# A change to a kernel

A Trainium2 kernel in raw Bass. Each change is traced through the code before it is run; then its result is given, and at the end why.

## The inputs

From the reference program:

~~~python
kernel_name = 'mk_cond_resid_d4_seqx_r8_c07b4d'
~~~

The reference program's inputs, by name, type and shape:

~~~text
x: float32 [32, 32, 256]
itok_B_1_198: int32 [32]
itok_B_0_6: int32 [32]
itok_Bx257_0_4111: int32 [32, 257]
itok_B_37_3939: int32 [32]
itok_B_0_15: int32 [32]
L0_cond_weights: float32 [200, 32, 32]
L1_cond_W: float32 [256, 256]
L1_cond_A: float32 [8, 16, 256]
L1_cond_Bm: float32 [8, 256, 16]
L1_cond_scalings: float32 [8]
L2_cond_Wq: float32 [256, 256]
L2_cond_Wk: float32 [128, 256]
L2_cond_Wv: float32 [128, 256]
L2_cond_Wo: float32 [256, 256]
L2_cond_q_norm_scale: float32 [32]
L2_cond_k_norm_scale: float32 [32]
L2_cond_k_blocks: float32 [4112, 4, 16, 32]
L2_cond_v_blocks: float32 [4112, 4, 16, 32]
L3_cond_W: float32 [16, 256, 256]
L3_cond_b: float32 [16, 256]
~~~

## The kernel

This version passes the check below. Parts that the changes do not touch are left out, as marked.

~~~python
from contextlib import ExitStack
import numpy as np
import concourse.bass as bass
from concourse import mybir
from concourse.alu_op_type import AluOpType as ALU
ACT = mybir.ActivationFunctionType
AX = mybir.AxisListType
F32 = mybir.dt.float32
BF16 = mybir.dt.bfloat16
I32 = mybir.dt.int32
P = 128
B, T, D = 32, 32, 256
KC = D // P
B4 = P // T
NT = B // B4
H, G, HD = 8, 4, 32
GS = H // G
KV = G * HD
BLOCK, WINDOW, NBLK = 16, 128, 257
SLOTS = 257
NPOOL = 16 * NBLK
SCALE = float(D) ** -0.5
EPS = 1e-6
THETA = 10000.0
ADAPTERS, RANK = 8, 16
EXPERTS = 16
WB = 11
KEYS = WB * BLOCK
KB = KEYS - P
BP, BT_ = P // BLOCK, WB - P // BLOCK
NU = 3
SEQS = (11, 11, 10)
PU = tuple(s * WB for s in SEQS)
UCOL = (0, PU[0], PU[0] + PU[1])
FLAT = B * WB
UNIT_OF = [b // SEQS[0] for b in range(B)]
NW = 3
NWI = B * NW
ROWS = NWI * BLOCK
NONE = 2000
PAIRS = B // 2
NE = 16
LAST = WINDOW + BLOCK - 2
BIG = 1e30
TWO_PI_HI = 6.28125
TWO_PI_MID = 0.0019350051879882812
TWO_PI_LO = 2 * np.pi - TWO_PI_HI - TWO_PI_MID
ROUND = 12582912.0
PI_SAFE = 3.1415925
EARLY = ("unit_seq", "unit_blk", "unit_row", "wr_seq", "wr_blk", "wr_row", "in_tile", "quad", "inv")
# ... lines 51 to 88 left out
def program(nc, x, cond, adapter_idx, table, kv_lens, expert_ids, W0, W1, A1, B1, s1, Wq, Wk, Wv, Wo, q_norm, k_norm,
# ... lines 90 to 92 left out
    def sb(name, shape, dt=F32):
        return ctx.enter_context(nc.sbuf_tensor(name, shape, dt))
    def sem(name):
        return ctx.enter_context(nc.semaphore(name))
    with ctx:
        wr_rows = nc.dram_tensor("wr_rows", [ROWS, 2 * KV], F32).ap()
        wr_blocks = wr_rows.rearrange("(p o) c -> p (o c)", o=BLOCK)
        kv_rows = nc.dram_tensor("kv_rows", [NU, P, BLOCK * 2 * KV], F32).ap()
        mask_rows = nc.dram_tensor("mask_rows", [P, KEYS + LAST], BF16).ap()
        cst = sb("cst", [P, cols.width])
        def C(name, parts=P, a=0, b=None):
            lo, hi = cols.at[name]
            return cst[0:parts, lo + a:(hi if b is None else lo + b)]
        ident = C("ident")
        ones = sb("ones", [P, P])
        eps = sb("eps", [P, 1])
        warm = sb("warm", [P, 2])
        natQ = sb("natQ", [P, 2 * 4 * D])
        nat = natQ[:, :].rearrange("p (c m d) -> p c m d", c=2, m=4)
        QT = natQ[:, :].rearrange("p (n b c) -> p n b c", n=NT, b=B4)
        natA = sb("natA", [P, D])
        natB = sb("natB", [P, KC, P])
        AT = sb("AT", [P, KC, P])
        BT = sb("BT", [P, D])
        WoT = sb("WoT", [P, GS, D])
        BKV = natA
# ... lines 119 to 134 left out
        S = kvn_m[:, 0:2 * 4 * KEYS].rearrange("p (i u j r) -> p i u j r", i=2, u=2, j=2)
# ... lines 136 to 140 left out
        PTA = x1_m[:, 0:2 * 4 * P].rearrange("p (i j u r) -> p i j u r", i=2, j=2, u=2)
        PTB = x1_m[:, 2 * 4 * P:2 * 4 * P + 2 * 2 * P].rearrange("p (i u r) -> p i u r", i=2, u=2)
# ... lines 143 to 145 left out
        be = [xaT[:, n * D:(n + 1) * D] for n in range(4)] + [natA[:, :], natB[:, :, :].rearrange("p c o -> p (c o)"),
                                                              AT[:, :, :].rearrange("p c o -> p (c o)"), BT[:, :]]
# ... lines 148 to 160 left out
        CH = BLOCK * 2 * KV
        blkp = [sb(f"blkp{u}", [P, CH]) for u in range(NU)]
        by_o = [t[:, :].rearrange("p (o k c) -> p o k c", o=BLOCK, k=2) for t in blkp]
        blkw = blkp[2]
        We = lambda b: blkp[(0, 2)[b % NE // 8]][:, (b % 8) * KC * D:(b % 8 + 1) * KC * D].rearrange("p (c o) -> p c o", c=KC)
        We4 = lambda g: blkp[(0, 2)[g % B4 // 2]][:, g % 2 * B4 * KC * D:(g % 2 + 1) * B4 * KC * D] \
            .rearrange("p (b c o) -> p b c o", b=B4, c=KC)
        kt_m = sb("kt_m", [P, B * KEYS])
        vm_m = sb("vm_m", [P, B * P])
        vt_m = sb("vt_m", [P, B * P])
        KT = kt_m[:, :].rearrange("p (b r) -> p b r", b=B)
        Vm = vm_m[:, :].rearrange("p (b c) -> p b c", b=B)
        Vt = vt_m[:, :].rearrange("p (b i c) -> p b i c", b=PAIRS, i=2)
        RAW = BLOCK * KV
        mask_m = sb("mask_m", [P, B * KEYS // 2])
        mask = mask_m[:, :].bitcast(BF16).rearrange("p (b r) -> p b r", b=B)
# ... lines 177 to 212 left out
        eid_i = sb("eid_i", [P, NT], I32)
# ... lines 214 to 220 left out
        bank = [ctx.enter_context(nc.psum_tensor(f"bank{i}", [P, 512], F32)) for i in range(8)]
# ... lines 222 to 231 left out
        s_perm = {i: sem(f"blocks_permuted{i[0]}{i[1]}") for i in raw}
# ... lines 233 to 239 left out
        s_l0, s_x1A = sem("mix_done"), sem("x1_kept")
# ... lines 241 to 244 left out
        s_an, s_ar, s_tr, s_rt = sem("angles_ready"), sem("angles_reduced"), sem("trig_ready"), sem("rotation_ready")
        s_kss, s_krt, s_qss, s_qrt, s_nstep, s_kready, s_qready = (sem(n) for n in (
            "k_sums_ready", "k_roots_ready", "q_sums_ready", "q_roots_ready", "norm_step", "k_ready", "q_ready"))
        s_span, s_spanm, s_spanw, s_shift, s_mask = (sem(n) for n in (
            "span_squared", "span_mask_ready", "span_mask_written", "shifts_ready", "masks_loaded"))
        s_vz = sem("v_tails_zeroed")
        s_vo, s_v = [sem(f"values_out{u}") for u in range(NU)], [sem(f"values_back{u}") for u in range(NU)]
        s_kt, s_ktk = sem("k_turned"), sem("k_turned_kept")
# ... lines 253 to 255 left out
        s_wo, s_x3, s_l3, s_res = sem("wo_done"), sem("x3_kept"), sem("layer3_done"), sem("result_ready")
        s_we = [sem(f"experts_loaded{i}") for i in range(NE // B4)]
        s_wx = sem("residual_added")
        s_be = [sem(f"expert_bias_loaded{i}") for i in range(2)]
        s_out = [sem(f"output_written{i}") for i in range(2)]
        turned_mix = xaT[0:T, :].rearrange("c (d n q) -> c n q d", n=NT, q=B4)
        mix_part = lambda h, q: (mix[T * q:T * q + T, 4 * h:4 * h + 4, T * q:T * q + T], turned_mix[:, 4 * h:4 * h + 4, q, :])
# ... lines 263 to 266 left out
        def permutation(i):
            u, kv = i
            n = P if u < NU else NWI
            dst = blkp[u] if u < NU else blkw
            return dst[0:n, :].rearrange("p (o k g d) -> p k g o d", o=BLOCK, k=2, g=G)[:, kv, :, :, :], \
                raw[i][0:n, :].rearrange("p (g o d) -> p g o d", g=G, o=BLOCK)
        MIX_DVE, MIX_ACT = ((0, 0), (0, 1), (0, 2), (1, 0), (1, 1)), ((0, 3), (1, 2), (1, 3))
        KT_BANK = (3, 4, 0, 7, 3, 4, 7, 0, 7, 0, 7, 7)
        KT_FREE = (0, 0, 0, 0, 1, 2, 4, 3, 7, 8, 9, 11)
        Q_BANK = (1, 2, 1, 2)
        QT_BANK = (5, 6)
        QT_STEP = {1: 4, 2: 5, 3: 6, 4: 7}
        KT_STEP = {0: (6, 7), 1: (8, 9), 2: (10,), 3: (11,)}
        L1_BANK = (5, 6)
        TURN, PV, PROJECT, LAYER3 = 1, 2, 4, 4
        ADD_X, KEEP_O, KEEP_X3, RESULT = 3, 4, 5, 6
# ... lines 283 to 288 left out
        def _(sp):
# ... lines 290 to 301 left out
            sp.dma_start(adp_i[:, :], adapter_idx.partition_broadcast(P)).then_inc(s_adp, 16)
            sp.dma_start(scal[:, :], s1.unsqueeze(1).broadcast_to([ADAPTERS, RANK])).then_inc(s_adp, 16)
            sp.dma_start(ids_i[:, :], expert_ids.partition_broadcast(P)).then_inc(s_ids, 16)
            for j, w in enumerate((q_norm, k_norm)):
                sp.dma_start(ns[:, j, 0, :], w.partition_broadcast(P)).then_inc(s_norms, 16)
            sp.dma_start(nat[:, :, 1, :], Wq.rearrange("(c p) d -> p c d", p=P)).then_inc(s_qw, 16)
            sp.dma_start(nat[:, :, 3, :], Wo.rearrange("(c p) d -> p c d", p=P)).then_inc(s_wo_l, 16)
            sp.wait_ge(s_spanm, 1)
            sp.dma_start(mask_rows, span_m[:, :]).then_inc(s_spanw, 16)
            sp.wait_ge(s_spanw, 16)
            sp.wait_ge(s_shift, 1)
            def load_mask(b):
                x = sp.value_load(shift_i[0:1, b:b + 1], min_val=0, max_val=LAST)
                sp.dma_start(mask[:, b, :], mask_rows[:, bass.ds(x, KEYS)]).then_inc(s_mask, 16)
            for b in range(8):
                load_mask(b)
            for kv in range(2):
                sp.wait_ge(s_perm[NU, kv], 1)
            sp.dma_start(wr_blocks, blkw[0:NWI, :]).then_inc(s_base, 16)
            for b in range(8, B):
                load_mask(b)
            sp.wait_ge(s_ids, 16)
            def expert(b):
                if b < NE:
                    if b % 8 == 0:
                        u = (0, 2)[b // 8]
                        sp.wait_ge(s_kt, 4 * (u + 1))
                        sp.wait_ge(s_vo[u], 16)
                else:
                    sp.wait_ge(s_l3, (b - NE) // B4 + 1)
                e = sp.value_load(ids_i[0:1, b:b + 1], min_val=0, max_val=EXPERTS - 1)
                sp.dma_start(We(b), W3[bass.ds(e, 1), :, :].rearrange("e (c p) o -> p (e c) o", p=P)) \
                    .then_inc(s_we[b % NE // B4], 16)
            def values_out(u):
                sp.wait_ge(s_patch[u], 16)
                sp.dma_start(kv_rows[u], blkp[u][:, :]).then_inc(s_vo[u], 16)
            def values_back(u):
                sp.wait_ge(s_vo[u], 16)
                if u == 0:
                    sp.wait_ge(s_vz, 2)
                    for i in ((0, 0), (0, 1)):
                        sp.wait_ge(s_perm[i], 1)
                b0, b1 = SEQS[0] * u, SEQS[0] * u + SEQS[u]
                src = kv_rows[u][0:PU[u], :].rearrange("(b j) (o k c) -> (j o) b k c", j=WB, o=BLOCK, k=2)[:, :, 1, :]
                for i in range(2):
                    b = b0 + (b0 + i) % 2
                    main, tail, lo = (KB, 0, KB) if i else (0, P, 0)
                    sp.dma_start(Vm[:, b:b1:2, :], src[main:main + P, b - b0::2, :]).then_inc(s_v[u], 16)
                    sp.dma_start(Vt[lo:lo + KB, b // 2:(b1 - 1 - i) // 2 + 1, i, :], src[tail:tail + KB, b - b0::2, :]).then_inc(s_v[u], 16)
            values_out(0)
            values_back(0)
            values_out(1)
            for b in range(4):
                expert(b)
            values_back(1)
            values_out(2)
            for b in range(4, 8):
                expert(b)
            values_back(2)
            for b in range(8, NE):
                expert(b)
            nxt = NE
# ... lines 364 to 373 left out
        def _(pool):
            ptt = pool.tensor_tensor
            steps = [0]
            def link(ins):
                steps[0] += 1
                ins.then_inc(s_ps, 1)
                pool.wait_ge(s_ps, steps[0])
# ... lines 381 to 387 left out
            def of_tokens(dst, src, add):
                link(ptt(sel8[:, :, :], src.rearrange("p (n b) -> p n b", b=B4), C("quad").unsqueeze(1).broadcast_to([P, NT, B4]), ALU.mult))
                link(ptt(sel8[:, :, 0:2], sel8[:, :, 0:2], sel8[:, :, 2:4], ALU.add))
                link(ptt(dst[:, :].unsqueeze(2), sel8[:, :, 0:1], sel8[:, :, 1:2], ALU.add))
                if add is not None:
                    link(ptt(dst[:, :], dst[:, :], add.broadcast_to([P, NT]), ALU.add))
# ... lines 394 to 396 left out
            ptt(ang[:, :, 0, :], pos[:, :].unsqueeze(2).broadcast_to([P, NT, HD // 2]),
                C("inv").unsqueeze(1).broadcast_to([P, NT, HD // 2]), ALU.mult).then_inc(s_an, 1)
            pool.wait_ge(s_tidx, 1)
            table_1 = table.rearrange("b s -> (b s)").unsqueeze(1)
            for u in (NU, 0, 1, 2):
                n = P
                pool.indirect_dma_start(out=tab_i[0:n, u:u + 1], out_offset=None, in_=table_1,
                                        in_offset=bass.IndirectOffsetOnAxis(ap=tidx_i[0:n, u:u + 1], axis=0)).then_inc(s_tab[u], 16)
            def load_blocks(i):
                u, kv = i
                n = P
                pool.wait_ge(s_tab[u], 16)
                pool.indirect_dma_start(out=raw[i][0:n, :], out_offset=None, in_=(pool_k, pool_v)[kv],
                                        in_offset=bass.IndirectOffsetOnAxis(ap=tab_i[0:n, u:u + 1], axis=0)).then_inc(s_raw[i], 16)
            pool.wait_ge(s_mixt, 1)
            for i in ((NU, 0), (NU, 1), (0, 0), (0, 1), (1, 0), (1, 1)):
                load_blocks(i)
            pool.wait_ge(s_l0, 4)
            load_blocks((2, 0))
            pool.wait_ge(s_vz, 1)
            load_blocks((2, 1))
            pool.wait_ge(s_wo_l, 16)
            for oc in range(KC):
                pool.tensor_copy(wo_s[:, oc, :].rearrange("p (s g d) -> p g s d", s=GS, g=G),
                                 nat[:, oc, 3, :].rearrange("p (g s d) -> p g s d", g=G, s=GS)).then_inc(s_wop, 1)
            pool.wait_ge(s_idf, 1)
            of_tokens(eid, idf[:, :], None)
            pool.sem_inc(s_eid, 1)
            pool.wait_ge(s_rowi, B4)
            pool.wait_ge(s_base, 16)
            for n in range(NT):
                if n % 4 == 0:
                    pool.wait_ge(s_kready, n // 4 + 1)
                    pool.wait_ge(s_vk, n // 4 + 1)
                pool.indirect_dma_start(out=wr_rows, out_offset=bass.IndirectOffsetOnAxis(ap=row_i[:, n:n + 1], axis=0),
                                        in_=kvn[:, n, :], in_offset=None, bounds_check=ROWS - 1, oob_is_err=False).then_inc(s_new, 16)
            pool.wait_ge(s_new, 16 * NT)
            pool.wait_ge(s_pidx, 1)
            for u in range(NU):
                for kv in range(2):
                    pool.wait_ge(s_perm[u, kv], 1)
                pool.indirect_dma_start(out=blkp[u][:, :], out_offset=None, in_=wr_blocks,
                                        in_offset=bass.IndirectOffsetOnAxis(ap=patch_i[:, u:u + 1], axis=0),
                                        bounds_check=NWI - 1, oob_is_err=False).then_inc(s_patch[u], 16)
            pool.wait_ge(s_eidi, 1)
            pool.wait_ge(s_l1, 4)
            for n in range(NT):
                pool.indirect_dma_start(out=be[n], out_offset=None, in_=b3,
                                        in_offset=bass.IndirectOffsetOnAxis(ap=eid_i[:, n:n + 1], axis=0)).then_inc(s_be[n // 4], 16)
            for p in range(PAIRS - 1):
                pool.wait_ge(s_ri, p + 1)
                e_ = pr[:, p % 2, :, :].rearrange("p u r -> p (u r)").rearrange("p (i r) -> p i r", i=4)
                pool.tensor_tensor(e_, e_, ri[:, p % 2, :].unsqueeze(2).broadcast_to([P, 4, KEYS]),
                                   ALU.mult).then_inc(s_pn, 1)
        @block.scalar
        def _(act):
            act.dma_start(cst[:, cols.early:], consts[:, cols.early:]).then_inc(s_cst, 16)
            act.dma_start(nat[:, :, 0, :], W1.rearrange("(c p) d -> p c d", p=P)).then_inc(s_w1, 16)
            act.wait_ge(s_set, 2)
            act.activation(warm[:, 0:1], eps[:, 0:1], ACT.Sin)
            act.wait_ge(s_cst, 16)
            act.activation(span[:, :], C("iota"), ACT.Square, bias=C("half")).then_inc(s_span, 1)
            square = lambda j: bank[j][:, :].rearrange("p (c o) -> p c o", c=2)
            act.wait_ge(s_kvT, 1)
# ... lines 461 to 463 left out
            for h, q in MIX_ACT:
                dst, src = mix_part(h, q)
                act.copy(dst, src).then_inc(s_mixA, 1)
            act.wait_ge(s_w1T, 1)
            act.copy(W1T, square(0)).then_inc(s_w1Tk, 1)
# ... lines 469 to 474 left out
            def keep_x1(h):
                for c in range(KC):
                    act.wait_ge(s_l0, 2 * h + c + 1)
                    act.copy(x1T[:, c, 512 * h:512 * h + 512], bank[(5, 6, 4, 3)[2 * h + c]][:, :]).then_inc(s_x1A, 1)
            def permute(i):
                dst, src = permutation(i)
                act.wait_ge(s_raw[i], 16)
                if i[0] == 2:
                    act.wait_ge(s_base, 16)
                act.copy(dst, src).then_inc(s_perm[i], 1)
            def keep_k(i):
                act.wait_ge(s_kp, i + 1)
                b_ = bank[1 + i][:, :].rearrange("p (t c) -> p t c", t=4)
                if i == 0:
                    act.wait_ge(s_perm[NU, 0], 1)
                act.activation(ksq[:, 4 * i:4 * i + 4, :], b_, ACT.Square).then_inc(s_kk, 1)
                act.copy(kvn[:, 4 * i:4 * i + 4, 0:KV], b_).then_inc(s_kk, 1)
            def keep_v(i):
                act.wait_ge(s_vp, i + 1)
                act.copy(kvn[:, 4 * i:4 * i + 4, KV:2 * KV], bank[3 + i][:, :].rearrange("p (t c) -> p t c", t=4)).then_inc(s_vk, 1)
            def root_k(h):
                act.wait_ge(s_kss, h + 1)
                act.activation(rstdk[:, 4 * h:4 * h + 4, :], ssk[:, 4 * h:4 * h + 4, :], ACT.Sqrt,
                               bias=eps[:, 0:1], scale=1.0 / HD).then_inc(s_krt, 1)
            def keep_qn(t):
                act.wait_ge(s_qp, t + 1)
                if t == 0:
                    act.wait_ge(s_woT, 1)
                b_ = bank[Q_BANK[t]][:, :].rearrange("p (j c) -> p j c", j=2)
                act.copy(qn[:, 2 * t:2 * t + 2, :], b_).then_inc(s_qk, 1)
                if t >= 2:
                    act.wait_ge(s_qss, t - 1)
                else:
                    act.wait_ge(s_kss, 2)
                    act.wait_ge(s_kready, 2)
                act.activation(q_sq(t).rearrange("p n h e -> p n (h e)"), b_, ACT.Square).then_inc(s_qk, 1)
            def root_q(h):
                act.wait_ge(s_qss, h + 1)
                act.activation(rstd[:, 2 * h:2 * h + 2, :], ssq[:, 2 * h:2 * h + 2, :], ACT.Sqrt,
                               bias=eps[:, 0:1], scale=1.0 / HD).then_inc(s_qrt, 1)
            def keep_qt(t, b_):
                act.wait_ge(s_qtr, t + 1 if t >= B4 else t // 2 * 2 + 2)
                act.copy(QT[:, t, :, :].rearrange("p b (s t) -> p s b t", s=GS),
                         b_.rearrange("p (s b t) -> p s b t", s=GS, b=B4)).then_inc(s_qt, 1)
            def keep_x2(k):
                act.wait_ge(s_l1, k + 1)
                act.copy(x2T[:, k % 2, 512 * (k // 2):512 * (k // 2) + 512], bank[L1_BANK[k % 2]][:, :]).then_inc(s_x2, 1)
            def keep_kt(c):
                u = c // 4
                act.wait_ge(s_kt, c + 1)
                dst = kt_m[:, SEQS[0] * u * KEYS:SEQS[0] * u * KEYS + PU[u] * BLOCK].rearrange("p (j o) -> p j o", o=BLOCK)
                act.copy(dst[:, :, 4 * (c % 4):4 * (c % 4) + 4],
                         bank[KT_BANK[c]][:, :].rearrange("p (o j) -> p j o", o=4)[:, 0:PU[u], :]).then_inc(s_ktk, 1)
            keep_x1(0)
            keep_x1(1)
# ... lines 530 to 543 left out
            permute((0, 1))
            keep_k(1)
            root_k(1)
            permute((1, 0))
            keep_v(1)
            act.wait_ge(s_woT, 1)
            act.copy(WoT[:, :, :], square(0)).then_inc(s_woTk, 1)
            permute((1, 1))
            keep_x2(0)
            keep_x2(1)
            keep_qn(0)
            root_q(0)
            keep_qn(1)
            root_q(1)
            permute((2, 1))
            keep_x2(2)
            keep_x2(3)
            keep_qn(2)
            act.wait_ge(s_perm[2, 1], 1)
            act.activation(vt_m[:, 0:RAW], ones[:, 0:1].broadcast_to([P, RAW]), ACT.Copy, scale=0.0).then_inc(s_vz, 1)
            root_q(2)
            keep_qn(3)
            root_q(3)
            act.activation(warm[:, 1:2], eps[:, 0:1], ACT.Exp)
            for c in range(6):
                if c == 0:
                    act.wait_ge(s_perm[1, 0], 1)
                    act.wait_ge(s_perm[1, 1], 1)
                keep_kt(c)
                if c == 3:
                    for t in range(2):
                        keep_qt(t, bank[QT_BANK[0]][:, t * D:t * D + D])
            for t in range(2):
                keep_qt(2 + t, bank[QT_BANK[1]][:, t * D:t * D + D])
            for n in range(PAIRS + TURN):
                if n < PAIRS:
                    for u in range(2):
# ... lines 581 to 585 left out
                            act.activation(pr_seq(n % 2, u, j), S[:, n % 2, u, j, :], ACT.Exp,
                                           bias=nb[:, n % 2, 2 * u + j:2 * u + j + 1], scale=-1.0,
                                           accum_out=rs[:, n % 2, 2 * u + j:2 * u + j + 1]).then_inc(s_exp, 1)
                for c in KT_STEP.get(n, ()):
                    keep_kt(c)
                p = n - TURN
                if 0 <= p < PAIRS:
                    act.wait_ge(s_pt, 2 * p + 1)
# ... lines 594 to 597 left out
                    act.copy(PTB[:, p % 2, :, :], bank[1][:, 0:2 * P].rearrange("p (u r) -> p u r", u=2)).then_inc(s_ptb, 1)
                    if n in QT_STEP:
                        keep_qt(QT_STEP[n], bank[1][:, D:2 * D])
        @block.vector
        def _(dve):
            ix = [0]
            def step(ins):
                ix[0] += 1
                ins.then_inc(s_ix, 1)
                dve.wait_ge(s_ix, ix[0])
            def side(ins):
                ix[0] += 1
                ins.then_inc(s_ix, 1)
            def settle():
                dve.wait_ge(s_ix, ix[0])
# ... lines 613 to 674 left out
            def scale_down(h):
                dve.wait_ge(s_xa, h + 1)
                if h == 0:
                    dve.wait_ge(s_am, 1)
                    dve.wait_ge(s_mix, 5)
                    dve.wait_ge(s_mixA, 3)
                tt(xaT[:, 512 * h:512 * h + 512].rearrange("p (b t) -> p b t", t=T),
                   bank[5 + h][:, :].rearrange("p (b t) -> p b t", t=T),
                   amask[:, 16 * h:16 * h + 16].unsqueeze(2).broadcast_to([P, 16, T]), ALU.mult).then_inc(s_xas, 1)
            def permute(i):
                dst, src = permutation(i)
                dve.wait_ge(s_raw[i], 16)
                if i[0] == 2:
                    dve.wait_ge(s_base, 16)
                cp(dst, src).then_inc(s_perm[i], 1)
            def rotations(j):
                for k in range(2):
                    for hf in range(2):
                        e = slice(HD // 2 * hf, HD // 2 * hf + HD // 2)
                        tt(rot[:, j, k, :, e], trig[:, :, 1 - k, :],
                           ns[:, j, k, e].unsqueeze(1).broadcast_to([P, NT, HD // 2]), ALU.mult).then_inc(s_rt, 1)
# ... lines 696 to 701 left out
            CNT = FLAT + NWI
# ... lines 703 to 724 left out
            def nlink(ins):
                nstep[0] += 1
                ins.then_inc(s_nstep, 1)
                dve.wait_ge(s_nstep, nstep[0])
# ... lines 729 to 733 left out
                def sums():
                    dve.wait_ge(kept, 2 * i + 2)
                    red(ss[:, tiles, :], sq, AX.X, ALU.add).then_inc(ready, 1)
                def scale():
                    dve.wait_ge(rooted, i + 1)
                    nlink(dve.reciprocal(rr[:, tiles, :], rr[:, tiles, :]))
                    nlink(tt(heads, heads, rr[:, tiles, :].unsqueeze(3).broadcast_to(whole), ALU.mult))
                def turn():
                    nstep[0] += 1
                    tt(cosp, heads, table_of(0), ALU.mult).then_inc(s_nstep, 1)
                    nlink(tt(sinp, heads, table_of(1), ALU.mult))
                def add():
                    nstep[0] += 2
                    tt(heads[:, :, :, e0], cosp[:, :, :, e0], sinp[:, :, :, e1], ALU.add).then_inc(s_nstep, 1)
                    tt(heads[:, :, :, e1], cosp[:, :, :, e1], sinp[:, :, :, e0], ALU.add).then_inc(s_nstep, 1)
                    dve.wait_ge(s_nstep, nstep[0])
                    dve.sem_inc(done, 1)
# ... lines 751 to 766 left out
            dve.wait_ge(s_eid, 1)
            cp(eid_i[:, :], eid[:, :]).then_inc(s_eidi, 1)
            rotations(0)
            permute((2, 0))
            dve.wait_ge(s_rt, 8)
            for i in range(4):
                for piece in q_part[i]:
                    piece()
            for n in range(PAIRS + RESULT):
                if n < PAIRS:
                    if n == 0:
                        dve.wait_ge(s_mask, 16 * B)
                        dve.wait_ge(s_new, 16 * NT)
                    if n >= 2:
                        dve.wait_ge(s_exp, 4 * (n - 1))
                    dve.wait_ge(s_sc, n + 1)
                    for u in range(2):
# ... lines 784 to 794 left out
                if 1 <= n <= PAIRS:
# ... lines 796 to 798 left out
                    if p == PAIRS - 1:
                        dve.wait_ge(s_ri, PAIRS)
                        dve.wait_ge(s_pn, PAIRS - 1)
                        e_ = pr[:, p % 2, :, :].rearrange("p u r -> p (u r)").rearrange("p (i r) -> p i r", i=4)
                        tt(e_, e_, ri[:, p % 2, :].unsqueeze(2).broadcast_to([P, 4, KEYS]), ALU.mult).then_inc(s_pn, 1)
                g = group_at(n, RESULT)
                if g is not None:
                    dve.wait_ge(s_l3, g + 1)
                    dve.wait_ge(s_be[g // 4], 64)
                    if g >= 2:
                        dve.wait_ge(s_out[g % 2], 16 * (g // 2))
                    tt(res[:, g % 2, :], bank[7][:, D:2 * D], be[g], ALU.add).then_inc(s_res, 1)
                g = group_at(n, KEEP_O)
                if g is not None:
                    dve.wait_ge(s_pv, 2 * g + 2)
                    if g >= 2:
                        dve.wait_ge(s_wo, g - 1)
                    cp(oT[:, g % 2, :, :, :].rearrange("p b s t -> p b (s t)"),
                       bank[0][:, 0:D].rearrange("p (b c) -> p b c", b=B4)).then_inc(s_ot, 1)
                g = group_at(n, ADD_X)
                if g is not None:
                    dve.wait_ge(s_we[g % B4], 16 * B4 * (g // B4 + 1))
                    for kc in range(KC):
                        w_ = We4(g)[:, :, kc, kc * P:(kc + 1) * P]
                        tt(w_, w_, ident.unsqueeze(1).broadcast_to([P, B4, P]), ALU.add).then_inc(s_wx, 1)
        @block.tensor
        def _(pe):
            mm, tr = pe.matmul, pe.transpose
            def turn_square(j, src, m):
                for kc in range(KC):
                    for oc in range(KC):
                        c0 = kc * D + oc * P
                        i_ = tr(bank[j][:, c0:c0 + P], src[:, oc, m, kc * P:(kc + 1) * P], ident)
                return i_
            def mix_down(h):
                pe.wait_ge(s_mix, (3, 5)[h])
                pe.wait_ge(s_mixA, (1, 3)[h])
                pe.wait_ge(s_x, 32)
                if h == 1:
                    pe.wait_ge(s_aTk, 2)
                for c in range(KC):
                    for t in range(4):
                        i_ = mm(bank[(5, 6, 4, 3)[2 * h + c]][:, t * P:(t + 1) * P], xin[:, 4 * h + t, c * P:(c + 1) * P],
                                mix[:, 4 * h + t, :], start=True, stop=True)
                    i_.then_inc(s_l0, 1)
            def down(h):
                pe.wait_ge(s_x1A, 2 * (h + 1))
                for kc in range(KC):
                    i_ = mm(bank[5 + h][:, :], AT[:, kc, :], x1T[:, kc, 512 * h:512 * h + 512], start=(kc == 0), stop=(kc == KC - 1))
                i_.then_inc(s_xa, 1)
# ... lines 849 to 862 left out
            def layer1(k):
                oc, h = k % 2, k // 2
                if k == 0:
                    pe.wait_ge(s_w1Tk, 1)
                    pe.wait_ge(s_aTk, 2)
                if k >= 2:
                    pe.wait_ge(s_x2, k - 1)
                o = bank[L1_BANK[k % 2]]
                for kc in range(KC):
                    mm(o[:, :], W1T[:, kc, oc * P:(oc + 1) * P], x1T[:, kc, 512 * h:512 * h + 512], start=(kc == 0), stop=False)
                mm(o[:, :], BT[:, oc * P:(oc + 1) * P], xaT[:, 512 * h:512 * h + 512], start=False, stop=True).then_inc(s_l1, 1)
# ... lines 874 to 887 left out
            def turn_q(t, b_):
                pe.wait_ge(s_qready, t // 2 + 1)
                for c in range(GS):
                    i_ = tr(b_[:, c * P:c * P + P], qn[:, t, c * KV:(c + 1) * KV], ident)
                i_.then_inc(s_qtr, 1)
            def turn_k(c):
                u = c // 4
                if c % 4 == 0:
                    pe.wait_ge(s_patch[u], 16)
                if c < 2:
                    pe.wait_ge(s_vk, c + 1)
                elif c == 2:
                    pe.wait_ge(s_woTk, 1)
                elif c == 3:
                    pe.wait_ge(s_qTk, 2)
                else:
                    pe.wait_ge(s_ktk, KT_FREE[c])
                for o in range(4):
                    i_ = tr(bank[KT_BANK[c]][:, o * P:o * P + PU[u]], by_o[u][0:PU[u], 4 * (c % 4) + o, 0, :], ident[0:PU[u], 0:PU[u]])
                i_.then_inc(s_kt, 1)
            def scores(p):
                if p == 0:
                    pe.wait_ge(s_qk, 8)
                    pe.wait_ge(s_ktk, 5)
                if p == 1:
                    pe.wait_ge(s_ktk, 6)
                for j in range(2):
                    pe.wait_ge(s_ktk, 4 * (UNIT_OF[2 * p + j] + 1))
                if p % 4 == 0:
                    pe.wait_ge(s_qt, p // 2 + 4 if p // 4 < 1 else 2 * (p // 4 + 1))
                if p:
                    pe.wait_ge(s_mx, 4 * p - 2)
                for j in range(2):
                    b = 2 * p + j
                    for u in range(2):
                        for k in range(2):
                            h = slice(HD * (2 * u + k), HD * (2 * u + k) + HD)
                            i_ = mm(bank[2 + (2 * p + u) % 3][GS * T * k:GS * T * k + GS * T, j * KEYS:(j + 1) * KEYS],
                                    QT[h, b // B4, b % B4, :], KT[h, b, :], start=True, stop=True)
                i_.then_inc(s_sc, 1)
            def turn_probs(p):
                pe.wait_ge(s_pn, p + 1)
                if p >= 2:
                    pe.wait_ge(s_pta, p - 1)
                else:
                    pe.wait_ge(s_qt, 4)
                for j in range(2):
                    for u in range(2):
                        i_ = tr(bank[5 + p % 2][:, (2 * j + u) * P:(2 * j + u + 1) * P], pr_main(p % 2, u, j), ident)
                i_.then_inc(s_pt, 1)
                if p >= 1:
                    pe.wait_ge(s_ptb, p)
                    if p + TURN - 1 in QT_STEP:
                        pe.wait_ge(s_qt, QT_STEP[p + TURN - 1] + 1)
                if p + TURN in QT_STEP:
                    turn_q(QT_STEP[p + TURN], bank[1][:, D:2 * D])
                for u in range(2):
                    i_ = tr(bank[1][:, u * P:(u + 1) * P], pr_tails(p % 2, u), ident)
                i_.then_inc(s_pt, 1)
            def pv(p):
                pe.wait_ge(s_pta, p + 1)
                pe.wait_ge(s_ptb, p + 1)
                if p == 0:
                    pe.wait_ge(s_ktk, 10)
                if p % 2 == 0 and p:
                    pe.wait_ge(s_ot, p // 2)
                pe.wait_ge(s_v[UNIT_OF[2 * p]], 64)
                pe.wait_ge(s_v[UNIT_OF[2 * p + 1]], 64)
                for j in range(2):
                    b = 2 * p + j
                    for tail in range(2):
                        for k in range(G):
                            o = bank[0][HD * k:HD * k + HD, (b % B4) * GS * T:(b % B4 + 1) * GS * T]
                            c = slice(GS * T * (k % 2), GS * T * (k % 2) + GS * T)
                            v = slice(HD * k, HD * k + HD)
                            if not tail:
                                mm(o, Vm[:, b, v], PTA[:, p % 2, j, k // 2, c], start=True, stop=False)
                            else:
                                i_ = mm(o, Vt[:, p, j, v], PTB[:, p % 2, k // 2, c], start=False, stop=True)
                i_.then_inc(s_pv, 1)
            def project(g):
                pe.wait_ge(s_ot, g + 1)
                if g:
                    pe.wait_ge(s_res, g)
                else:
                    pe.wait_ge(s_ktk, 12)
                for oc in range(KC):
                    for s in range(GS):
                        i_ = mm(bank[7][:, oc * P:(oc + 1) * P], WoT[:, s, oc * P:(oc + 1) * P], oT[:, g % 2, :, s, :],
                                start=(s == 0), stop=(s == GS - 1))
                i_.then_inc(s_wo, 1)
            def layer3(g):
                pe.wait_ge(s_x3, g + 1)
                pe.wait_ge(s_wx, KC * (g + 1))
                o = bank[7][:, D:2 * D]
                for j in range(B4):
                    b = B4 * g + j
                    for kc in range(KC):
                        i_ = mm(o[T * j:T * j + T, :], x3T[:, g % 2, kc, T * j:T * j + T], We(b)[:, kc, :],
                                start=(kc == 0), stop=(kc == KC - 1))
                i_.then_inc(s_l3, 1)
# ... lines 989 to 1022 left out
            CNT = FLAT + NWI
# ... lines 1024 to 1040 left out
            pe.wait_ge(s_wop, KC)
            pe.wait_ge(s_rowi, B4)
            for s in range(GS):
                for oc in range(KC):
# ... lines 1045 to 1055 left out
            for c in range(4):
                turn_k(c)
            pe.wait_ge(s_x2, 4)
            for t in range(2):
                turn_q(t, bank[QT_BANK[0]][:, t * D:t * D + D])
            for c in range(4, 6):
                turn_k(c)
            for t in range(2):
                turn_q(2 + t, bank[QT_BANK[1]][:, t * D:t * D + D])
            scores(0)
            for n in range(PAIRS):
                if n + 1 < PAIRS:
                    scores(n + 1)
                for c in KT_STEP.get(n, ()):
                    turn_k(c)
                g = group_at(n, PROJECT)
                if g is not None:
                    project(g)
# ... lines 1074 to 1076 left out
                    pv(n - PV)
                if g is not None:
                    layer3(g)
            pv(PAIRS - 2)
            turn_probs(PAIRS - 1)
            project(NT - 2)
            pv(PAIRS - 1)
# ... lines 1084 to 1086 left out
_INS = ["x", "itok_B_1_198", "itok_B_0_6", "itok_Bx257_0_4111", "itok_B_37_3939", "itok_B_0_15", "L0_cond_weights",
# ... lines 1088 to 1090 left out
def kernel(**inputs):
# ... lines 1092 to 1095 left out
    for name in _INS:
        a = np.ascontiguousarray(inputs[name])
        arrays[f"in_{name}"] = a
        args.append(nc.dram_tensor(f"in_{name}", a.shape, mybir.dt.from_np(a.dtype), kind="ExternalInput").ap())
    c = Columns().data
    arrays["in_consts"] = c
    args.append(nc.dram_tensor("in_consts", c.shape, F32, kind="ExternalInput").ap())
    args.append(nc.dram_tensor("out", (B, T, D), F32, kind="ExternalOutput").ap())
# ... lines 1104 to 1107 left out
~~~

## The check

Each version is built for the chip and then run in the instruction-level simulator with its race detector on. The run must end, and the outputs must be finite and agree with the reference within bounds. A version can fail by a data race, a semaphore race, a deadlock, NaN or inf, wrong values, a read of memory that it has not written, or a refusal by the build. The simulator fills memory that was never written with NaN and refuses most reads of bytes that still belong to an earlier tile.

## Change 1, to the kernel above

~~~diff
--- before.py
+++ after.py
@@ -40,6 +40,7 @@
 NONE = 2000
 PAIRS = B // 2
 NE = 16
+MB = 8
 LAST = WINDOW + BLOCK - 2
 BIG = 1e30
 TWO_PI_HI = 6.28125
@@ -97,7 +98,7 @@
     with ctx:
         wr_rows = nc.dram_tensor("wr_rows", [ROWS, 2 * KV], F32).ap()
         wr_blocks = wr_rows.rearrange("(p o) c -> p (o c)", o=BLOCK)
-        kv_rows = nc.dram_tensor("kv_rows", [NU, P, BLOCK * 2 * KV], F32).ap()
+        v_rows = nc.dram_tensor("v_rows", [NU, P, BLOCK, KV], F32).ap()
         mask_rows = nc.dram_tensor("mask_rows", [P, KEYS + LAST], BF16).ap()
         cst = sb("cst", [P, cols.width])
         def C(name, parts=P, a=0, b=None):
@@ -162,8 +163,8 @@
         blkp = [sb(f"blkp{u}", [P, CH]) for u in range(NU)]
         by_o = [t[:, :].rearrange("p (o k c) -> p o k c", o=BLOCK, k=2) for t in blkp]
         blkw = blkp[2]
-        We = lambda b: blkp[(0, 2)[b % NE // 8]][:, (b % 8) * KC * D:(b % 8 + 1) * KC * D].rearrange("p (c o) -> p c o", c=KC)
-        We4 = lambda g: blkp[(0, 2)[g % B4 // 2]][:, g % 2 * B4 * KC * D:(g % 2 + 1) * B4 * KC * D] \
+        We = lambda b: blkp[b % NE // 8][:, (b % 8) * KC * D:(b % 8 + 1) * KC * D].rearrange("p (c o) -> p c o", c=KC)
+        We4 = lambda g: blkp[g % B4 // 2][:, g % 2 * B4 * KC * D:(g % 2 + 1) * B4 * KC * D] \
             .rearrange("p (b c o) -> p b c o", b=B4, c=KC)
         kt_m = sb("kt_m", [P, B * KEYS])
         vm_m = sb("vm_m", [P, B * P])
@@ -245,8 +246,9 @@
         s_an, s_ar, s_tr, s_rt = sem("angles_ready"), sem("angles_reduced"), sem("trig_ready"), sem("rotation_ready")
         s_kss, s_krt, s_qss, s_qrt, s_nstep, s_kready, s_qready = (sem(n) for n in (
             "k_sums_ready", "k_roots_ready", "q_sums_ready", "q_roots_ready", "norm_step", "k_ready", "q_ready"))
-        s_span, s_spanm, s_spanw, s_shift, s_mask = (sem(n) for n in (
-            "span_squared", "span_mask_ready", "span_mask_written", "shifts_ready", "masks_loaded"))
+        s_span, s_spanm, s_spanw, s_shift = (sem(n) for n in (
+            "span_squared", "span_mask_ready", "span_mask_written", "shifts_ready"))
+        s_mask = [sem(f"masks_loaded{i}") for i in range(B // MB)]
         s_vz = sem("v_tails_zeroed")
         s_vo, s_v = [sem(f"values_out{u}") for u in range(NU)], [sem(f"values_back{u}") for u in range(NU)]
         s_kt, s_ktk = sem("k_turned"), sem("k_turned_kept")
@@ -271,12 +273,14 @@
             return dst[0:n, :].rearrange("p (o k g d) -> p k g o d", o=BLOCK, k=2, g=G)[:, kv, :, :, :], \
                 raw[i][0:n, :].rearrange("p (g o d) -> p g o d", g=G, o=BLOCK)
         MIX_DVE, MIX_ACT = ((0, 0), (0, 1), (0, 2), (1, 0), (1, 1)), ((0, 3), (1, 2), (1, 3))
-        KT_BANK = (3, 4, 0, 7, 3, 4, 7, 0, 7, 0, 7, 7)
-        KT_FREE = (0, 0, 0, 0, 1, 2, 4, 3, 7, 8, 9, 11)
+        KT_BANK = (3, 4, 0, 7, 0, 7, 0, 7, 7, 7, 7, 7)
+        KT_FREE = (0, 0, 0, 0, 3, 4, 5, 6, 8, 9, 10, 11)
         Q_BANK = (1, 2, 1, 2)
         QT_BANK = (5, 6)
-        QT_STEP = {1: 4, 2: 5, 3: 6, 4: 7}
-        KT_STEP = {0: (6, 7), 1: (8, 9), 2: (10,), 3: (11,)}
+        QT_STEP = {3: 4, 4: 5, 6: 6, 7: 7}
+        KT_STEP = {0: (4, 5), 1: (6, 7), 2: (8, 9), 3: (10, 11)}
+        Q_STEP = {0: (2, 1), 1: (2, 2), 2: (2, 3), 3: (3, 1), 4: (3, 2), 5: (3, 3)}
+        BIAS_STEP = 2
         L1_BANK = (5, 6)
         TURN, PV, PROJECT, LAYER3 = 1, 2, 4, 4
         ADD_X, KEEP_O, KEEP_X3, RESULT = 3, 4, 5, 6
@@ -312,19 +316,17 @@
             sp.wait_ge(s_shift, 1)
             def load_mask(b):
                 x = sp.value_load(shift_i[0:1, b:b + 1], min_val=0, max_val=LAST)
-                sp.dma_start(mask[:, b, :], mask_rows[:, bass.ds(x, KEYS)]).then_inc(s_mask, 16)
-            for b in range(8):
-                load_mask(b)
+                sp.dma_start(mask[:, b, :], mask_rows[:, bass.ds(x, KEYS)]).then_inc(s_mask[b // MB], 16)
             for kv in range(2):
                 sp.wait_ge(s_perm[NU, kv], 1)
             sp.dma_start(wr_blocks, blkw[0:NWI, :]).then_inc(s_base, 16)
-            for b in range(8, B):
+            for b in range(2 * MB):
                 load_mask(b)
             sp.wait_ge(s_ids, 16)
             def expert(b):
                 if b < NE:
                     if b % 8 == 0:
-                        u = (0, 2)[b // 8]
+                        u = b // 8
                         sp.wait_ge(s_kt, 4 * (u + 1))
                         sp.wait_ge(s_vo[u], 16)
                 else:
@@ -334,7 +336,7 @@
                     .then_inc(s_we[b % NE // B4], 16)
             def values_out(u):
                 sp.wait_ge(s_patch[u], 16)
-                sp.dma_start(kv_rows[u], blkp[u][:, :]).then_inc(s_vo[u], 16)
+                sp.dma_start(v_rows[u, 0:PU[u]], by_o[u][0:PU[u], :, 1, :]).then_inc(s_vo[u], 16)
             def values_back(u):
                 sp.wait_ge(s_vo[u], 16)
                 if u == 0:
@@ -342,21 +344,27 @@
                     for i in ((0, 0), (0, 1)):
                         sp.wait_ge(s_perm[i], 1)
                 b0, b1 = SEQS[0] * u, SEQS[0] * u + SEQS[u]
-                src = kv_rows[u][0:PU[u], :].rearrange("(b j) (o k c) -> (j o) b k c", j=WB, o=BLOCK, k=2)[:, :, 1, :]
+                src = v_rows[u, 0:PU[u]].rearrange("(b j) o c -> (j o) b c", j=WB)
                 for i in range(2):
                     b = b0 + (b0 + i) % 2
                     main, tail, lo = (KB, 0, KB) if i else (0, P, 0)
                     sp.dma_start(Vm[:, b:b1:2, :], src[main:main + P, b - b0::2, :]).then_inc(s_v[u], 16)
                     sp.dma_start(Vt[lo:lo + KB, b // 2:(b1 - 1 - i) // 2 + 1, i, :], src[tail:tail + KB, b - b0::2, :]).then_inc(s_v[u], 16)
             values_out(0)
+            for b in range(2 * MB, 2 * MB + 4):
+                load_mask(b)
             values_back(0)
-            values_out(1)
             for b in range(4):
                 expert(b)
+            values_out(1)
+            for b in range(2 * MB + 4, 3 * MB):
+                load_mask(b)
             values_back(1)
-            values_out(2)
             for b in range(4, 8):
                 expert(b)
+            values_out(2)
+            for b in range(3 * MB, B):
+                load_mask(b)
             values_back(2)
             for b in range(8, NE):
                 expert(b)
@@ -409,12 +417,8 @@
                 pool.indirect_dma_start(out=raw[i][0:n, :], out_offset=None, in_=(pool_k, pool_v)[kv],
                                         in_offset=bass.IndirectOffsetOnAxis(ap=tab_i[0:n, u:u + 1], axis=0)).then_inc(s_raw[i], 16)
             pool.wait_ge(s_mixt, 1)
-            for i in ((NU, 0), (NU, 1), (0, 0), (0, 1), (1, 0), (1, 1)):
+            for i in ((NU, 0), (NU, 1), (0, 0), (0, 1)):
                 load_blocks(i)
-            pool.wait_ge(s_l0, 4)
-            load_blocks((2, 0))
-            pool.wait_ge(s_vz, 1)
-            load_blocks((2, 1))
             pool.wait_ge(s_wo_l, 16)
             for oc in range(KC):
                 pool.tensor_copy(wo_s[:, oc, :].rearrange("p (s g d) -> p g s d", s=GS, g=G),
@@ -422,6 +426,14 @@
             pool.wait_ge(s_idf, 1)
             of_tokens(eid, idf[:, :], None)
             pool.sem_inc(s_eid, 1)
+            for kv in range(2):
+                pool.wait_ge(s_perm[NU, kv], 1)
+            load_blocks((1, 0))
+            load_blocks((1, 1))
+            pool.wait_ge(s_l0, 4)
+            load_blocks((2, 0))
+            pool.wait_ge(s_vz, 1)
+            load_blocks((2, 1))
             pool.wait_ge(s_rowi, B4)
             pool.wait_ge(s_base, 16)
             for n in range(NT):
@@ -432,22 +444,27 @@
                                         in_=kvn[:, n, :], in_offset=None, bounds_check=ROWS - 1, oob_is_err=False).then_inc(s_new, 16)
             pool.wait_ge(s_new, 16 * NT)
             pool.wait_ge(s_pidx, 1)
-            for u in range(NU):
+            def patch(u):
                 for kv in range(2):
                     pool.wait_ge(s_perm[u, kv], 1)
                 pool.indirect_dma_start(out=blkp[u][:, :], out_offset=None, in_=wr_blocks,
                                         in_offset=bass.IndirectOffsetOnAxis(ap=patch_i[:, u:u + 1], axis=0),
                                         bounds_check=NWI - 1, oob_is_err=False).then_inc(s_patch[u], 16)
+            patch(0)
+            patch(1)
+            pool.wait_ge(s_vo[0], 16)
+            patch(2)
             pool.wait_ge(s_eidi, 1)
             pool.wait_ge(s_l1, 4)
-            for n in range(NT):
-                pool.indirect_dma_start(out=be[n], out_offset=None, in_=b3,
-                                        in_offset=bass.IndirectOffsetOnAxis(ap=eid_i[:, n:n + 1], axis=0)).then_inc(s_be[n // 4], 16)
             for p in range(PAIRS - 1):
                 pool.wait_ge(s_ri, p + 1)
                 e_ = pr[:, p % 2, :, :].rearrange("p u r -> p (u r)").rearrange("p (i r) -> p i r", i=4)
                 pool.tensor_tensor(e_, e_, ri[:, p % 2, :].unsqueeze(2).broadcast_to([P, 4, KEYS]),
                                    ALU.mult).then_inc(s_pn, 1)
+                n = p - BIAS_STEP
+                if 0 <= n < NT:
+                    pool.indirect_dma_start(out=be[n], out_offset=None, in_=b3,
+                                            in_offset=bass.IndirectOffsetOnAxis(ap=eid_i[:, n:n + 1], axis=0)).then_inc(s_be[n % 2], 16)
         @block.scalar
         def _(act):
             act.dma_start(cst[:, cols.early:], consts[:, cols.early:]).then_inc(s_cst, 16)
@@ -544,37 +561,31 @@
             permute((0, 1))
             keep_k(1)
             root_k(1)
-            permute((1, 0))
             keep_v(1)
             act.wait_ge(s_woT, 1)
             act.copy(WoT[:, :, :], square(0)).then_inc(s_woTk, 1)
-            permute((1, 1))
             keep_x2(0)
             keep_x2(1)
             keep_qn(0)
             root_q(0)
             keep_qn(1)
             root_q(1)
-            permute((2, 1))
+            act.wait_ge(s_perm[2, 1], 1)
+            act.activation(vt_m[:, 0:RAW], ones[:, 0:1].broadcast_to([P, RAW]), ACT.Copy, scale=0.0).then_inc(s_vz, 1)
             keep_x2(2)
             keep_x2(3)
             keep_qn(2)
-            act.wait_ge(s_perm[2, 1], 1)
-            act.activation(vt_m[:, 0:RAW], ones[:, 0:1].broadcast_to([P, RAW]), ACT.Copy, scale=0.0).then_inc(s_vz, 1)
-            root_q(2)
             keep_qn(3)
-            root_q(3)
-            act.activation(warm[:, 1:2], eps[:, 0:1], ACT.Exp)
-            for c in range(6):
+            for c in range(4):
                 if c == 0:
                     act.wait_ge(s_perm[1, 0], 1)
                     act.wait_ge(s_perm[1, 1], 1)
                 keep_kt(c)
-                if c == 3:
-                    for t in range(2):
-                        keep_qt(t, bank[QT_BANK[0]][:, t * D:t * D + D])
-            for t in range(2):
-                keep_qt(2 + t, bank[QT_BANK[1]][:, t * D:t * D + D])
+            for t in range(4):
+                keep_qt(t, bank[QT_BANK[t // 2]][:, t % 2 * D:t % 2 * D + D])
+            root_q(2)
+            root_q(3)
+            act.activation(warm[:, 1:2], eps[:, 0:1], ACT.Exp)
             for n in range(PAIRS + TURN):
                 if n < PAIRS:
                     for u in range(2):
@@ -586,8 +597,8 @@
                             act.activation(pr_seq(n % 2, u, j), S[:, n % 2, u, j, :], ACT.Exp,
                                            bias=nb[:, n % 2, 2 * u + j:2 * u + j + 1], scale=-1.0,
                                            accum_out=rs[:, n % 2, 2 * u + j:2 * u + j + 1]).then_inc(s_exp, 1)
-                for c in KT_STEP.get(n, ()):
-                    keep_kt(c)
+                if n in KT_STEP:
+                    keep_kt(KT_STEP[n][0])
                 p = n - TURN
                 if 0 <= p < PAIRS:
                     act.wait_ge(s_pt, 2 * p + 1)
@@ -598,6 +609,8 @@
                     act.copy(PTB[:, p % 2, :, :], bank[1][:, 0:2 * P].rearrange("p (u r) -> p u r", u=2)).then_inc(s_ptb, 1)
                     if n in QT_STEP:
                         keep_qt(QT_STEP[n], bank[1][:, D:2 * D])
+                if n in KT_STEP:
+                    keep_kt(KT_STEP[n][1])
         @block.vector
         def _(dve):
             ix = [0]
@@ -767,16 +780,20 @@
             dve.wait_ge(s_eid, 1)
             cp(eid_i[:, :], eid[:, :]).then_inc(s_eidi, 1)
             rotations(0)
-            permute((2, 0))
+            for i in ((1, 0), (1, 1), (2, 0), (2, 1)):
+                permute(i)
             dve.wait_ge(s_rt, 8)
-            for i in range(4):
+            for i in range(2):
                 for piece in q_part[i]:
                     piece()
+            for i in range(2, 4):
+                q_part[i][0]()
             for n in range(PAIRS + RESULT):
                 if n < PAIRS:
                     if n == 0:
-                        dve.wait_ge(s_mask, 16 * B)
                         dve.wait_ge(s_new, 16 * NT)
+                    if n % (MB // 2) == 0:
+                        dve.wait_ge(s_mask[2 * n // MB], 16 * MB)
                     if n >= 2:
                         dve.wait_ge(s_exp, 4 * (n - 1))
                     dve.wait_ge(s_sc, n + 1)
@@ -804,7 +821,7 @@
                 g = group_at(n, RESULT)
                 if g is not None:
                     dve.wait_ge(s_l3, g + 1)
-                    dve.wait_ge(s_be[g // 4], 64)
+                    dve.wait_ge(s_be[g % 2], 16 * (g // 2 + 1))
                     if g >= 2:
                         dve.wait_ge(s_out[g % 2], 16 * (g // 2))
                     tt(res[:, g % 2, :], bank[7][:, D:2 * D], be[g], ALU.add).then_inc(s_res, 1)
@@ -815,6 +832,9 @@
                         dve.wait_ge(s_wo, g - 1)
                     cp(oT[:, g % 2, :, :, :].rearrange("p b s t -> p b (s t)"),
                        bank[0][:, 0:D].rearrange("p (b c) -> p b c", b=B4)).then_inc(s_ot, 1)
+                if n in Q_STEP:
+                    i, piece = Q_STEP[n]
+                    q_part[i][piece]()
                 g = group_at(n, ADD_X)
                 if g is not None:
                     dve.wait_ge(s_we[g % B4], 16 * B4 * (g // B4 + 1))
@@ -908,11 +928,7 @@
             def scores(p):
                 if p == 0:
                     pe.wait_ge(s_qk, 8)
-                    pe.wait_ge(s_ktk, 5)
-                if p == 1:
-                    pe.wait_ge(s_ktk, 6)
-                for j in range(2):
-                    pe.wait_ge(s_ktk, 4 * (UNIT_OF[2 * p + j] + 1))
+                pe.wait_ge(s_ktk, 4 * (UNIT_OF[2 * p + 1] + 1))
                 if p % 4 == 0:
                     pe.wait_ge(s_qt, p // 2 + 4 if p // 4 < 1 else 2 * (p // 4 + 1))
                 if p:
@@ -948,7 +964,7 @@
                 pe.wait_ge(s_pta, p + 1)
                 pe.wait_ge(s_ptb, p + 1)
                 if p == 0:
-                    pe.wait_ge(s_ktk, 10)
+                    pe.wait_ge(s_ktk, 7)
                 if p % 2 == 0 and p:
                     pe.wait_ge(s_ot, p // 2)
                 pe.wait_ge(s_v[UNIT_OF[2 * p]], 64)
@@ -1056,18 +1072,14 @@
             for c in range(4):
                 turn_k(c)
             pe.wait_ge(s_x2, 4)
-            for t in range(2):
-                turn_q(t, bank[QT_BANK[0]][:, t * D:t * D + D])
-            for c in range(4, 6):
-                turn_k(c)
-            for t in range(2):
-                turn_q(2 + t, bank[QT_BANK[1]][:, t * D:t * D + D])
+            for t in range(4):
+                turn_q(t, bank[QT_BANK[t // 2]][:, t % 2 * D:t % 2 * D + D])
             scores(0)
             for n in range(PAIRS):
                 if n + 1 < PAIRS:
                     scores(n + 1)
-                for c in KT_STEP.get(n, ()):
-                    turn_k(c)
+                if n in KT_STEP:
+                    turn_k(KT_STEP[n][0])
                 g = group_at(n, PROJECT)
                 if g is not None:
                     project(g)
@@ -1077,6 +1089,8 @@
                     pv(n - PV)
                 if g is not None:
                     layer3(g)
+                if n in KT_STEP:
+                    turn_k(KT_STEP[n][1])
             pv(PAIRS - 2)
             turn_probs(PAIRS - 1)
             project(NT - 2)
~~~

### Trace

1. Diff in order, without judgement.
   - `MB = 8`; `kv_rows` becomes `v_rows` (V only); `We`/`We4` move from `blkp[0]`,`blkp[2]` to `blkp[0]`,`blkp[1]`.
   - `s_mask` becomes four semaphores.
   - `KT_BANK`, `KT_FREE`, `QT_STEP`, `KT_STEP` change; `Q_STEP`, `BIAS_STEP` are new.
   - SP: `wr_blocks` goes ahead of all masks; masks, values and experts interleave differently.
   - Pool: units 1 and 2 load later behind `s_perm[NU, kv]`; `patch(2)` waits `s_vo[0]`; the `be[n]` loads enter the pair loop, onto `s_be[n % 2]`.
   - ACT: `permute` of (1,0), (1,1), (2,1) leaves; the Vt zeroing moves up; `keep_kt` splits around the probability copies.
   - DVE: four permutes; q pieces of tiles 2, 3 in the pair loop; new waits on `s_mask` and `s_be`.
   - PE: `scores`, `pv`, `turn_q`, `turn_k` orders and waits follow.

2. Does `v_rows` match its readers? `v_rows[u, 0:PU[u]]` takes `by_o[u][0:PU[u], :, 1, :]`, shape (121 or 110, 16, 128). The reader views it as `(j o) b c` with j=11, giving 176 key rows; main and tail cover 128 and 48 of them. Only rows 0:PU are read, the rows written, after `s_vo[u] >= 16`. Closed.

3. Are expert weights loaded over live blocks? `expert(0)` waits `s_kt >= 4` and `s_vo[0] >= 16`, so K of unit 0 has been turned and V written out. `expert(8)` uses u=1: `s_kt >= 8` covers turns 4 to 7 and `s_vo[1]` covers the V read. Slots 16 and up wait on `s_l3`. `blkp[2]` no longer receives weights. Closed.

4. Masks: could the moved loads hit a live buffer, or pass early? All loads now follow both `s_perm[NU, kv]` waits, which is later than before for the first eight. Each `s_mask[i]` gets 8 × 16 = 128, and DVE at n=0, 4, 8, 12 waits for 128 on index 0, 1, 2, 3, the full sum. No partial count exists. Closed by the total.

5. KT banks. c=4 uses bank 0, last held by c=2, and waits `s_ktk >= 3`. c=5 uses bank 7 after c=3: 4. c=6 waits 5, c=7 waits 6. c=8 to 11 use bank 7 and wait 8, 9, 10, 11. `pv(0)` uses bank 0 and waits 7, so c=6 has been copied. `project(0)` uses bank 7 and waits 12. `scores(0)` uses banks 2 and 3, `scores(1)` banks 4 and 2; the wait of 4 proves c=0 and c=1 left banks 3 and 4. PE and ACT both take the first turn of each step early and the second late. Closed.

6. Q pieces. Sums of tiles 2 and 3 run before the loop, so ACT's `root_q(2)` and `root_q(3)` have their inputs. DVE adds piece 3 of tile 2 at n=2; PE's `turn_q(4)` belongs to `turn_probs(2)` and waits `s_qready >= 3`. `turn_q(6)` belongs to p=5; DVE finishes piece (3,3) at n=5. `scores(8)` needs `s_qt >= 6`, filled in steps 3 and 4; `scores(12)` needs 8, filled by step 7. The scratch used inside `norm_rotate` is left out, so nothing is claimed on its aliasing.

7. Could the permute move deadlock? DVE's `permute((1, 0))` needs pool loads that follow `s_eid` and `s_perm[NU, kv]`; `(2, 1)` needs `s_l0 >= 4` and `s_vz >= 1`. ACT's printed zeroing waits `s_perm[2, 1]`, so the first `s_vz` increment lies in an unprinted line. ACT reaches that zeroing after `root_q(1)`, which needs DVE sums after the permutes; DVE does not wait for the zeroing there. `blkp[2]` is still guarded by `s_base` in DVE's `permute`. Pool's wait on `s_vo[0]` before `patch(2)` needs SP's `values_out(0)`, which needs only `patch(0)`. No cycle appears in printed lines.

8. The biases. Pool writes, at p=2 to 9, `be[0]` to `be[7]`, each with `.then_inc(s_be[n % 2], 16)`. So `s_be[0]` collects n=0, 2, 4, 6 and `s_be[1]` collects n=1, 3, 5, 7. DVE waits `dve.wait_ge(s_be[g % 2], 16 * (g // 2 + 1))`: g=0 waits 16 and g=2 waits 32 on `s_be[0]`; g=6 waits 64, the full sum.
   Earlier, every wait asked for 64 of the four loads on its semaphore. Is `be[2]` issued only after `be[0]` has landed?

9. Pool issues `be[0]` after p=2 and `be[2]` after p=4. Between them it waits only `s_ri >= 4` and `s_ri >= 5`, softmax counts. No pool line waits on `s_be`, and no other printed wait depends on the load of `be[0]` before g=0's result.
   DVE's group 0 result comes with an offset `RESULT = 6`, while the p=4 reciprocal sums belong to DVE steps 1 to 16, about n=5. `group_at` is unprinted, but with a loop of `PAIRS + RESULT` steps the first result fits n=6 or 7. Thus `be[2]` may be issued before DVE tests `s_be[0] >= 16`.

10. Does queue order save it? The Trainium skill's DMA page says completion increments come as +1 from each of the 16 engines, that two DMAs in flight sharing one semaphore can meet the first one's count with mixed increments, and that issue on one queue does not order completion. Thus 10 counts from `be[0]` plus 6 from `be[2]` satisfy 16, while part of `be[0]` is not landed. DVE then reads `be[0]` in the `res` add.
   The same holds for g=1 against `be[3]`, and for g=2 waiting 32 against `be[4]`. This stays open.

11. Contrast with other shared counts. `s_out[g % 2]` is waited before the result slot is reused, so its next write follows the earlier completion. `s_we` second rounds follow `s_l3`, which follows the first rounds' consumption. `s_v`, `s_mask` and `s_new` wait for totals. Only `s_be` has an intermediate count with later increments unordered against it. The destination buffers of the biases are still guarded by `s_l1 >= 4`.

12. Weighing. The reorganised banks, masks and expert slots close on printed waits. The fault left is the wait on `s_be[g % 2]`, which the increments of `be[n]` and `be[n + 2]` can both meet. It is a property of the ordering, so a detector should report it even when data happens to arrive in time; the unordered read of `be[g]` is its consequence. The forecast is a semaphore race, with the unseen scratch aliasing as a lesser risk.

Verdict before the run: it fails with a semaphore race (chance of passing: 12 in 100).

### Result

The version failed with a semaphore race.

~~~text
SemaphoreRace: DVE (I-1839) waits for semaphore $238 expert_bias_loaded0 >= 16, which can be met by Pool (I-1111) (incremented it to 16) and also by Pool (I-1121) (incremented it to 32): on hardware the wait may pass after either.
~~~

## Trying a fix

Steps 8 to 10 found this: $238 is `s_be[0]`; DVE waits for 16 there, `be[0]` takes it to 16 and `be[2]` to 32. Pool must see the earlier load complete before issuing the next on either semaphore. This also covers `s_be[1]` and all later rounds without more semaphores.

~~~diff
--- before.py
+++ after.py
@@ -464,4 +464,6 @@
                 n = p - BIAS_STEP
                 if 0 <= n < NT:
+                    if n >= 2:
+                        pool.wait_ge(s_be[n % 2], 16 * (n // 2))
                     pool.indirect_dma_start(out=be[n], out_offset=None, in_=b3,
                                             in_offset=bass.IndirectOffsetOnAxis(ap=eid_i[:, n:n + 1], axis=0)).then_inc(s_be[n % 2], 16)
~~~

Before `be[n]` is issued, Pool waits for the whole count of the earlier loads on its semaphore. The increments of `be[n + 2]` therefore follow those that DVE's wait counts. The new waits ask 16, 32 and 48, all from loads already issued, so they add no cycle. No semaphore or buffer is added. The main risk is a second fault hidden behind the first, such as scratch aliasing in the left-out lines of the q pieces. Chance of passing: 82 in 100.

The patched version passed the check.

The run confirms that ordering each bias load after the completion of the earlier one on its semaphore satisfies the check; the patched version was not run on a chip. This cures the fault. It gives up having `be[n]` and `be[n + 2]` in flight together, and Pool's later multiplies queue behind the new wait. "Pool must see the earlier load complete" is too strong: issuing the next load after DVE's test would also do.

## Why change 1 failed

The deciding rule is from the Trainium skill's DMA page: sixteen engines each add 1 independently, so two DMAs in flight on one semaphore can mix counts. A chip could therefore read a partly landed bias (not run).

In the original kernel the four loads of `s_be[n // 4]` were met by `dve.wait_ge(s_be[g // 4], 64)`, the full total, which protected the shared semaphore.

The trace in hindsight. The trace's forecast was right. Steps 8 to 10 decided it. The message settles the doubt in step 9, which leaned on the unprinted `group_at` and `s_ri` lines.

False steps:
- Steps 1 and 6, "tiles 2, 3" and "tiles 2 and 3": parts 2 and 3 cover tiles 4 to 7, as `ssq[:, 2 * h:2 * h + 2, :]` shows.
- Step 7, "needs only `patch(0)`": SP must also pass its earlier waits, `s_perm[NU, kv]` and `s_ids` among them.

Step 6 left the scratch in `norm_rotate` open; the patched version keeps those moves and passed.

To carry over. When DMA loads sharing a semaphore change from one wait for the total to a wait per load, check that each next load is issued only after the previous count was tested or after the loads it counts have completed. Otherwise give each load in flight its own semaphore.
